# A change to a kernel

A Trainium2 kernel in Tile. Each change is traced through the code before it is run; then its result is given, and at the end why.

## The inputs

From the reference program:

~~~python
kernel_name = 'mk_adaln_d1_jaxref_r4_076eb0'
~~~

The reference program's inputs, by name, type and shape:

~~~text
L0_attn_hidden_states: float32 [2, 1024, 1024]
L0_attn_Wqkv: float32 [3072, 1024]
L0_attn_q_ln_w: float32 [1024]
L0_attn_q_ln_b: float32 [1024]
L0_attn_k_ln_w: float32 [1024]
L0_attn_k_ln_b: float32 [1024]
L0_attn_Wout: float32 [1024, 1024]
L0_ffn_Wg: float32 [2752, 1024]
L0_ffn_Wu: float32 [2752, 1024]
L0_ffn_Wd: float32 [1024, 2752]
L0_ffn_ag: float32 [2752]
L0_ffn_au: float32 [2752]
L0_ffn_ad: float32 [1024]
L0_c: float32 [2, 1024]
L0_wmod: float32 [1024, 6144]
~~~

## The kernel

This version passes the check below. Parts that the changes do not touch are left out, as marked.

~~~python
import itertools
from contextlib import ExitStack
import numpy as np
import concourse.bass as bass
import concourse.tile as tile
from concourse import mybir
from concourse.bass import ds, ts
from concourse.masks import make_identity
from concourse._compat import with_exitstack
FP = mybir.dt.float32
AF = mybir.ActivationFunctionType
ALU = mybir.AluOpType
PSUM = bass.MemoryType.PSUM
DRAM = bass.MemoryType.DRAM
P = 128
H = 32
HD = 32
CLIP = 8.0
EPS = 1e-5
# ... lines 20 to 50 left out
):
    nc = tc.nc
    B, S, D = x.shape
    INTER = wg_t.shape[1]
    KC = D // P
    NT = S // P
    NIC = (INTER + P - 1) // P
    NMOD = wmod.shape[1] // D
    HALF = D // 2
    const = ctx.enter_context(tc.tile_pool(name="const", bufs=1))
    dram = ctx.enter_context(tc.tile_pool(name="dram", bufs=1, space=DRAM))
    x1_dram = [
        dram.tile([P, D], FP, tag=f"x1_{t}", name=f"x1_{t}") for t in range(B * NT)
# ... lines 64 to 66 left out
    ones = const.tile([P, P], FP, name="ones")
    nc.gpsimd.memset(ones, 1.0)
    eps_t = const.tile([P, 1], FP, name="eps_t")
# ... lines 70 to 88 left out
    vt = const.tile([P, NR], FP, name="vt")
    modt = const.tile([P, NMOD, KC, B], FP, name="modt")
    with tc.tile_pool(name="prep", bufs=1) as prep, tc.tile_pool(
        name="wmod", bufs=4
    ) as wmp, tc.tile_pool(name="prep_ps", bufs=6, space=PSUM) as pps, tc.tile_pool(
        name="prep_tp", bufs=1, space=PSUM
    ) as ptp:
        rows = prep.tile([P, P], FP, name="rows")
# ... lines 97 to 101 left out
        rest = INTER - full * P
# ... lines 103 to 160 left out
    def normalize(dst, t, small, nm):
        st = small.tile([P, 2, 6], FP, tag="st", name=f"st_{nm}")
        for j in range(2):
            nc.vector.bn_stats(st[:, j, :], t[:, ts(j, HALF)])
        mv = small.tile([P, 2], FP, tag="mv", name=f"mv_{nm}")
        nc.vector.bn_aggr(mv, st)
        sd = small.tile([P, 1], FP, tag="sd", name=f"sd_{nm}")
        nc.scalar.activation(sd, mv[:, 1:2], AF.Sqrt, bias=eps_t)
        rstd = small.tile([P, 1], FP, tag="rstd", name=f"rstd_{nm}")
        nc.vector.reciprocal(rstd, sd)
        nc.vector.tensor_scalar(dst, t, mv[:, 0:1], rstd, ALU.subtract, ALU.mult)
# ... lines 172 to 182 left out
    with tc.tile_pool(name="qkv", bufs=1) as qkvp:
        for b in range(B):
# ... lines 185 to 187 left out
            with tc.tile_pool(name="hT", bufs=1) as hp, tc.tile_pool(
                name="wq", bufs=12
            ) as wqp, tc.tile_pool(name="xin", bufs=2) as xp, tc.tile_pool(
                name="raw", bufs=2
            ) as rawp, tc.tile_pool(name="qsmall", bufs=4) as sm, tc.tile_pool(
                name="mm_ps", bufs=2, space=PSUM
            ) as mmp, tc.tile_pool(name="tp_ps", bufs=4, space=PSUM) as tpp:
                hT = hp.tile([P, KC, S], FP, tag="hT", name=f"hT_{b}")
                for t in range(NT):
                    xt = xp.tile([P, D], FP, tag="xt", name=f"xt_{b}_{t}")
# ... lines 198 to 243 left out
            with tc.tile_pool(name="wo", bufs=1) as wop, tc.tile_pool(
                name="att", bufs=3
            ) as ap_, tc.tile_pool(name="tok", bufs=2) as tkp, tc.tile_pool(
                name="asmall", bufs=4
            ) as sm, tc.tile_pool(name="sc_ps", bufs=2, space=PSUM) as scp, tc.tile_pool(
                name="pt_ps", bufs=2, space=PSUM
            ) as ptp, tc.tile_pool(name="av_ps", bufs=2, space=PSUM) as avp:
# ... lines 251 to 259 left out
                        sums = sm.tile([P, H], FP, tag="sums", name=f"sums_{b}_{qt}")
# ... lines 261 to 286 left out
                def turned(qt, h, p):
                    pT = ap_.tile([P, NT, P], FP, tag="pT", name=f"pT_{b}_{qt}_{h}")
                    for g in range(0, qt + 1, 4):
                        n = min(4, qt + 1 - g)
                        tp = ptp.tile([P, 4, P], FP, tag="tp", name=f"pt_{b}_{qt}_{h}_{g}")
                        for j in range(n):
                            nc.tensor.transpose(tp[:, j, :], p[:, ts(g + j, P)], ident)
                        if (g // 4 + h) % 2 == 0:
                            nc.vector.tensor_copy(pT[:, g : g + n, :], tp[:, 0:n, :])
                        else:
                            nc.scalar.copy(pT[:, g : g + n, :], tp[:, 0:n, :])
                    return pT
# ... lines 299 to 335 left out
                units = [(qt, h) for qt in range(NT) for h in range(H)]
# ... lines 337 to 351 left out
    with tc.tile_pool(name="ffn", bufs=1) as fp, tc.tile_pool(name="fsmall", bufs=3) as sm:
# ... lines 353 to 355 left out
        with tc.tile_pool(name="xn", bufs=2) as xp, tc.tile_pool(
            name="tp2_ps", bufs=4, space=PSUM
        ) as tpp, tc.tile_pool(name="gb_ps", bufs=1, space=PSUM) as gbp:
# ... lines 359 to 361 left out
            for t in range(B * NT):
                b = t // NT
                nc.sync.dma_start(x2[t], x1_dram[t])
                xn = xp.tile([P, D], FP, tag="xn", name=f"xn_{t}")
# ... lines 366 to 374 left out
        with tc.tile_pool(name="wgu", bufs=2) as wp, tc.tile_pool(
            name="wd", bufs=2
        ) as wdp, tc.tile_pool(name="act", bufs=3) as acp, tc.tile_pool(
            name="gu_ps", bufs=2, space=PSUM
        ) as gup, tc.tile_pool(name="dn_ps", bufs=4, space=PSUM) as dnp:
# ... lines 380 to 391 left out
            for i in range(NIC):
# ... lines 393 to 408 left out
                for tb in range(B * S // 512):
# ... lines 410 to 417 left out
                    sg = acp.tile([P, 512], FP, tag="sg", name=f"sg_{i}_{tb}")
# ... lines 419 to 450 left out
):
    nc = tc.nc
    B, S, D = x.shape
    INTER = wg_t.shape[1]
    KC = D // P
    NT = S // P
    NIC = (INTER + P - 1) // P
    NMOD = wmod.shape[1] // D
    HALF = D // 2
    QB = 512
    flag = ctx.enter_context(tc.tile_pool(name="flag", bufs=1))
    bad_i = flag.tile([1, 1], mybir.dt.int32, name="bad_i")
    work = ctx.enter_context(ExitStack())
    const = work.enter_context(tc.tile_pool(name="const", bufs=1))
    dram = ctx.enter_context(tc.tile_pool(name="dram", bufs=1, space=DRAM))
    x1_dram = [
        dram.tile([P, D], FP, tag=f"x1_{t}", name=f"x1_{t}") for t in range(B * NT)
    ]
    hop_dram = [
        [dram.tile([P, 7, KC // 2, P], FP, tag=f"hop_{b}_{j}", name=f"hop_{b}_{j}") for j in range(NT // 2)]
        for b in range(B)
    ]
    qk_dram = [
        [dram.tile([P, KC, S], FP, tag=f"qk_{b}_{r}", name=f"qk_{b}_{r}") for r in range(2)]
        for b in range(B)
    ]
    v_dram = [dram.tile([P, NT, D], FP, tag=f"v_{b}", name=f"v_{b}") for b in range(B)]
    ao_dram = [
# ... lines 479 to 484 stand in the diff
            for b in range(B)
        ]
        for n in ("sum", "rec")
    )
    NSB = INTER // (4 * P)
    REST = [(r, min(P, INTER - r)) for r in range(NSB * 4 * P, INTER, P)]
    assert len(REST) == 2 and REST[0][1] == P and REST[1][1] <= 64 and B == 2
    NJ = NT // 2
    h2_dram = [
        [dram.tile([P, KC, 2, P], FP, tag=f"h2_{b}_{j}", name=f"h2_{b}_{j}") for j in range(NJ)]
        for b in range(B)
    ]
    bop_dram = {
        o: dram.tile([P, 7, NJ, 2, P], FP, tag=f"bop_{o}", name=f"bop_{o}") for o in OUTER
    }
    wd_dram = {
        o: dram.tile([P, NSB, 2, HALF], FP, tag=f"wdop_{o}", name=f"wdop_{o}")
        for o in ("T1", "T2", "T3", "T4")
    }
    AOUT = ("A11", "A12", "S2", "S1", "S3", "S4", "A22")
    act_dram = {
        q: dram.tile([P, NSB, 2, 2, HALF], FP, tag=f"act_{q}", name=f"act_{q}") for q in AOUT
    }
    rest_dram = [
        dram.tile([P, B, NJ, 2, P], FP, tag=f"actr_{r}", name=f"actr_{r}") for r in range(2)
# ... lines 510 to 512 left out
    ones = const.tile([P, P], FP, name="ones")
    nc.gpsimd.memset(ones, 1.0)
    eps_t = const.tile([P, 1], FP, name="eps_t")
    nc.gpsimd.memset(eps_t, EPS)
    kw = const.tile([P, NT, H], FP, name="kw")
    with tc.tile_pool(name="kwp", bufs=1) as kwp:
        for span, e, h0, h1 in ((128, 7, 0, 4), (256, 6, 4, 8), (QB, 4, 8, H)):
# ... lines 520 to 531 left out
    R_QW = B * KC
    R_QB, R_KW, R_KB, R_AD = R_QW + KC, R_QW + 2 * KC, R_QW + 3 * KC, R_QW + 4 * KC
    R_AG = R_AD + KC
    R_AU = R_AG + NIC
    NR = R_AU + NIC
    vt = const.tile([P, NR], FP, name="vt")
    modt = const.tile([P, NMOD, KC, B], FP, name="modt")
# ... lines 539 to 575 left out
    def mod_load(pool, eng, g, k, n0):
        wm = pool.tile([P, 1024], FP, tag="wm", name=f"wm_{g}_{k}_{n0}")
        tc.keep_in_program_order(eng.dma_start(wm, wmod[ts(k, P), ds(g * GC + n0 * 512, 1024)]))
        return wm
    early = ctx.enter_context(ExitStack())
    qpools = [
        early.enter_context(tc.tile_pool(name=n, bufs=k))
        for n, k in (("a", 2), ("w", 1), ("raw", 4), ("part", 1), ("qs", 1), ("xin", 2), ("qsmall", 2))
    ]
    with tc.tile_pool(name="prep", bufs=1) as prep, tc.tile_pool(
        name="wmod", bufs=2 * KC
    ) as wmp, tc.tile_pool(name="prep_ps", bufs=1, space=PSUM) as pps:
# ... lines 588 to 598 left out
        )
        mps = pps.tile([P, 512], FP, name="mps")
        for k in range(KC):
            for n in range(2):
# ... lines 603 to 608 stand in the diff
            nc.scalar.dma_start(rows[r : r + KC, :], v.rearrange("(k p) -> k p", p=P))
        full = INTER // P
        rest = INTER - full * P
        for r, v, at in ((R_AG, ag, 0), (R_AU, au, 64)):
            nc.scalar.dma_start(
                rows[r : r + full, :], v[0 : full * P].rearrange("(k p) -> k p", p=P)
            )
            if rest:
                nc.scalar.dma_start(
                    rows[r + full : r + full + 1, at : at + rest], v[full * P : INTER].rearrange("(o p) -> o p", o=1)
                )
        vps = pps.tile([P, P], FP, name="vps")
        nc.tensor.transpose(vps, rows, ident)
        nc.vector.tensor_copy(vt, vps[:, 0:NR])
        nc.vector.tensor_scalar_mul(vt[:, R_QW : R_QB + KC], vt[:, R_QW : R_QB + KC], SCALE)
    def spread(dst, m, b, small, psum_tile, ks=None):
        for j, k in enumerate(range(KC) if ks is None else ks):
            dg = small.tile([P, P], FP, tag="dg", name=f"dg_{m}_{b}_{k}")
            nc.vector.tensor_scalar_mul(dg, ident, modt[:, m, k, b : b + 1])
            tc.keep_in_program_order(
# ... lines 629 to 635 stand in the diff
            st = small.tile([P, 2, 6], FP, tag=f"st{m}", name=f"st_{nm}_{m}")
# ... lines 637 to 656 stand in the diff
            self.at, self.nt = 0, 0
        def pair(self):
            self.at ^= 1
            return self.b[self.at], self.b[1 - self.at]
        def turn(self):
            self.nt = (self.nt + 1) % (len(self.b) - 2)
            return self.b[2 + self.nt]
    SEVEN = (
        ("x", "A11", "B11", "P1"), ("y", "A12", "B21", "P2"), ("x", "S2", "T2", "U2"),
        ("y", "S1", "T1", "P5"), ("x", "S3", "T3", "U3"), ("y", "S4", "B22", "P53"),
        ("x", "A22", "T4", "U6"),
# ... lines 668 to 670 left out
    SLOT = {q: i for i, q in enumerate(("A11", "A12", "S3", "A22", "S1", "S2", "S4"))}
    def sums_a(a, e0, e1):
        v = {q: a[:, i] for q, i in SLOT.items()}
        e0.tensor_add(v["S1"], v["S3"], v["A22"])
# ... lines 675 to 695 stand in the diff
            first = q in ("P1", "P2", "P5")
            for j in range(KC // 2):
                matmul(
# ... lines 699 to 714 stand in the diff
    def column(t, r):
        return lambda k: t[:, r + k : r + k + 1]
    class Todo:
        def __init__(self, banks):
            self.banks, self.list = banks, []
        def add(self, go):
            self.list.append(go)
        def run(self, n):
            for _ in range(min(n, len(self.list))):
                self.list.pop(0)(self.banks.turn())
                yield TURN
        def places(self, q0, n):
            order = [q for _, _, _, q in SEVEN]
            def between(q):
# ... lines 729 to 779 stand in the diff
                part_t = {}
                def read(q, bank):
                    if q in ("P1", "U2", "P5"):
                        part_t[q] = partp.tile([P, 512], FP, tag=q, name=f"{q}_{b}_{part}_{j}")
                        nc.scalar.copy(part_t[q], bank)
                        return
                    m, n = QUAD[q]
                    dst = raws[m][:, ts(n, HALF)]
                    if q == "U6":
                        nc.vector.tensor_scalar(dst, bank, CLIP, -CLIP, ALU.min, ALU.max)
# ... lines 790 to 809 stand in the diff
                                    qk_dram[b][part][:, :, ds(2 * j * P, 2 * P)],
                                    qs.rearrange("p k m t -> p k (m t)"),
                                )
                        todo.add(go)
    def behind(ins, first):
        tc.add_manual_dep(
            ins.ins, first.ins.name,
# ... lines 817 to 819 left out
    settled = set()
    def attention(b, pools, adder, banks):
        chp, prp, rsp, scp, avp = pools
        groups = [(qb, k) for qb in range(S // QB) for k in range(KC)]
        units = [(qb, k, jb) for qb, k in groups for jb in range(4 * qb + 4)]
        chunks = {}
        acc = {}
        def chunk(i):
            if i < len(groups) and i not in chunks:
# ... lines 829 to 832 left out
                vc = chp.tile([P, NT, P], FP, tag="cv", name=f"cv_{b}_{i}")
                nc.sync.dma_start(qc, qk_dram[b][0][:, k, ds(qb * QB, QB)])
# ... lines 835 to 837 left out
        def scores(qb, k, jb):
# ... lines 839 to 845 left out
            for half in (1, 0):
# ... lines 847 to 851 left out
                for g in range(2):
                    r0 = (2 * half + g) * HD
                    ins = matmul(
# ... lines 855 to 878 left out
        def weigh(qb, k, jb, ps):
# ... lines 880 to 883 left out
            if jb == 0:
                acc[0] = avp.tile([P, QB], FP, tag="av", name=f"av_{b}_{k}_{qb}")
                acc[1] = ps
            vs = chunks[qb * KC + k][2][:, jb, :]
            for g in range(4):
                matmul(
                    acc[0][ts(g, HD), ds(off, n)], vs[:, ts(g, HD)], ps[g // 2][:, g % 2, 0:n],
                    start=(jb == 0), stop=(jb == last),
                )
            if jb == last:
                ao = rsp.tile([P, QB], FP, tag="ao", name=f"aot_{b}_{k}_{qb}")
                nc.scalar.copy(ao, acc[0])
                nc.sync.dma_start(ao_dram[b][qb][:, k, :], ao)
            if jb:
# ... lines 898 to 908 stand in the diff
            nc.sync.dma_start(
                sum_dram[b][qb][4 * k : 4 * k + 4, :], rs.rearrange("(g r) q -> g r q", g=4)[:, 0, :]
            )
            if k == KC - 1:
                reciprocals(qb)
        def reciprocals(qb):
# ... lines 915 to 917 left out
            nc.vector.reciprocal(rc, rc)
# ... lines 919 to 921 left out
            settled.add((b, qb))
        def width(u):
            qb, k, jb = u
            return (qb + 1) * QB - max(qb * QB, jb * P)
        def us(u):
            return (0.2 + width(u) / 512) * SLOW.get(u[1], 1.0)
# ... lines 928 to 934 stand in the diff
            if due and due[0][0] == i:
                settle(*due.pop(0)[1:])
                yield 1.2
            if i >= LAG and queue:
# ... lines 939 to 945 stand in the diff
        a = d = 0.0
        live = True
        for us in itertools.chain([0.0], att):
            a += us
            while live and d / dense_us < a / att_us + lead:
                us = next(dense, -1.0)
                if us is None:
                    break
                live = us >= 0.0
                d += us
        for _ in dense:
            pass
    def alone(dense):
        for _ in dense:
            pass
    def inner_b(o, block, j, pool, eng):
        v = block.rearrange("p (q c) h t -> p q c h t", q=2)
        b11, b12, b21, b22 = v[:, 0, :, 0], v[:, 0, :, 1], v[:, 1, :, 0], v[:, 1, :, 1]
        t_ = pool.tile([P, 4, 2, P], FP, tag="inner", name=f"inner_{o}_{j}", bufs=2)
        eng.tensor_sub(t_[:, 0], b12, b11)
        eng.tensor_sub(t_[:, 1], b22, t_[:, 0])
        eng.tensor_sub(t_[:, 2], b22, b12)
        eng.tensor_sub(t_[:, 3], b21, t_[:, 1])
        to = bop_dram[o]
        for r, src_ in ((0, b11), (1, b21), (2, b22)):
            nc.sync.dma_start(to[:, r, j], src_)
        nc.sync.dma_start(to[:, 3:7, j], t_)
    def down_weights(s, pool):
        w = pool.tile([P, 4, D], FP, tag="wdr", name=f"wdr_{s}")
        nc.sync.dma_start(w, wd_t[ds(s * 4 * P, 4 * P), :].rearrange("(j p) e -> p j e", p=P))
        B11, B12, B21, B22 = (
            w[:, 2 * kh : 2 * kh + 2, ts(n, HALF)] for kh, n in ((0, 0), (0, 1), (1, 0), (1, 1))
        )
        ot = pool.tile([P, 4, 2, HALF], FP, tag="wdo", name=f"wdo_{s}")
        nc.vector.tensor_sub(ot[:, 0], B12, B11)
        nc.vector.tensor_sub(ot[:, 1], B22, ot[:, 0])
        nc.vector.tensor_sub(ot[:, 2], B22, B12)
        nc.vector.tensor_sub(ot[:, 3], B21, ot[:, 1])
        for r, o in enumerate(("T1", "T2", "T3", "T4")):
            nc.sync.dma_start(wd_dram[o][:, s], ot[:, r])
    def down_operand(o, l, c):
        if o in wd_dram:
            return wd_dram[o][:, :, l, ts(c, 256)]
# ... lines 989 to 995 stand in the diff
        ga = gap_.tile([P, D], FP, tag="ga", name=f"ga_{b}_{js[0]}")
# ... lines 997 to 1003 stand in the diff
            for g in range(4):
                nc.sync.dma_start(
                    rb[ts(g, HD)],
                    rec_dram[b][qb].rearrange("(k g) q -> g k q", g=4)[g][:, ds(y0, 2 * P)].partition_broadcast(HD),
                )
            a = {
                q: ap_.tile(
                    [P, KC // 2, P], FP, tag=q, name=f"ao{q}_{b}_{j}",
                    bufs=2 if q in ("A21", "A22") else None,
                )
                for q in ("A11", "A12", "A21", "A22", "S1", "S2", "S4")
            }
            for m, kh, q, eng in (
                (1, 1, "A22", nc.vector), (1, 0, "A21", nc.gpsimd), (0, 0, "A11", nc.vector), (0, 1, "A12", nc.gpsimd),
            ):
                nc.sync.dma_start(a[q], ao_dram[b][qb][:, ds(kh * 4, 4), ds(y0 + m * P, P)])
                eng.tensor_mul(a[q], a[q], rb[:, ds(kh * 4, 4), ts(m, P)])
            nc.vector.tensor_add(a["S1"], a["A21"], a["A22"])
            nc.vector.tensor_sub(a["S2"], a["S1"], a["A11"])
            a["S3"] = a["A21"]
            nc.gpsimd.tensor_sub(a["S3"], a["A11"], a["A21"])
            nc.gpsimd.tensor_sub(a["S4"], a["A12"], a["S2"])
            return a
        for j in js:
            while (b, 2 * j * P // QB) not in settled:
                yield None
            qts = (2 * j, 2 * j + 1)
            a = operand(j)
            xs = []
            for m in range(2):
                xr = tkp.tile([P, D], FP, tag="xr", name=f"xr_{b}_{qts[m]}")
                nc.sync.dma_start(xr, x[b, ts(qts[m], P), :])
                xs.append(xr)
            part_t = {}
            def read(q, bank):
                if q in ("P1", "U2", "P5"):
                    part_t[q] = partp.tile([P, 512], FP, tag=q, name=f"o{q}_{b}_{j}")
                    nc.scalar.copy(part_t[q], bank)
# ... lines 1042 to 1044 left out
                if q == "U6":
                    nc.vector.tensor_mul(yg, ga[:, ts(n, HALF)], bank)
                else:
                    nc.vector.tensor_add(yg, part_t[MATE[q]], bank)
# ... lines 1049 to 1087 stand in the diff
        nc.vector.tensor_sub(t1, lo1, t1)
        nc.vector.tensor_sub(t2, hi1, t1)
        nc.gpsimd.tensor_sub(t3, hi1, lo1)
        nc.gpsimd.tensor_sub(t4, t4, t2)
        for o, v, eng in (
            ("T2", t2, nc.vector), ("T1", t1, nc.vector), ("T3", t3, nc.gpsimd),
            ("B22", hi1, nc.vector), ("T4", t4, nc.gpsimd),
        ):
            inner_b(o, v, j, inner_pool, eng)
    ATT_US, QKV_US, OUT_US, REST_US = 218.0, 365.0, 123.0, 62.0
    def halves(half, jb):
        return (nc.vector, nc.gpsimd)[half]
    def mostly(half, jb):
        return nc.gpsimd if half and jb % 2 else nc.vector
    def rest_weights(pool):
        w = [pool.tile([P, KC, P], FP, name=f"restw{r}") for r in range(3)]
        (r0, n0), (r1, n1) = REST
        nc.gpsimd.memset(w[2], 0.0)
        for dst, src_, r, n in (
            (w[0], wg_t, r0, n0), (w[1], wu_t, r0, n0),
            (w[2][:, :, 0:n1], wg_t, r1, n1), (w[2][:, :, 64 : 64 + n1], wu_t, r1, n1),
# ... lines 1109 to 1120 stand in the diff
                for k in range(KC):
# ... lines 1122 to 1129 stand in the diff
            )
            nc.vector.scalar_tensor_tensor(
                ac[:, 0], ps[1], vt[:, R_AU + ib : R_AU + ib + 1], sg[:, 0], ALU.mult, ALU.mult
            )
            nc.vector.scalar_tensor_tensor(
                ac[64 : 64 + n1, 1], ps[2][64 : 64 + n1],
                vt[64 : 64 + n1, R_AU + ib + 1 : R_AU + ib + 2], sg[64 : 64 + n1, 1], ALU.mult, ALU.mult,
            )
            nc.sync.dma_start(rest_dram[0][:, b, j], ac[:, 0].rearrange("p (h t) -> p h t", h=2))
# ... lines 1139 to 1149 stand in the diff
                AHEAD = 5
                loaded = [mod_load(wmr, nc.sync, *pieces[i]) for i in range(AHEAD)]
                def late(todo, part, j):
                    per = -(-len(pieces) // NT)
                    first = ((part - 1) * (NT // 2) + j) * per
                    for i in range(first, min(first + per, len(pieces))):
                        def go(bank, i=i):
                            g, k, n0 = pieces[i]
                            if i + AHEAD < len(pieces):
# ... lines 1159 to 1168 stand in the diff
                att.enter_context(tc.tile_pool(name=n, bufs=k, side="right"))
                for n, k in (("chunk", 2), ("prob", 6), ("rs", 1))
            ] + [
# ... lines 1172 to 1180 stand in the diff
                st.enter_context(tc.tile_pool(name=n, bufs=k))
                for n, k in (("oga", 1), ("ao", 1), ("tok", 4), ("opart", 1))
            ]
# ... lines 1184 to 1214 stand in the diff
        nc.vector.tensor_scalar(least_r, least_r, RS_MIN, None, ALU.is_ge)
        nc.vector.tensor_mul(most, most, least_r)
        nc.vector.tensor_reduce(low, most, mybir.AxisListType.X, ALU.min)
        lows = fps.tile([1, P], FP, name="lows")
# ... lines 1219 to 1224 left out
    STAGES = (
        ("A11", "B11", None, "X"), ("A12", "B21", "X", "C"), ("S2", "T2", "X", "X"),
        ("S1", "T1", None, "Z"), ("S3", "T3", "X", "X"), ("S4", "B22", "T", "T"),
        ("A22", "T4", "X", "X"),
    )
    CHAIN = tuple((c_, qa, qb_, q) for c_, qa, qb_, q in SEVEN)
    def merge(q, bank, to, frm, part_t, pool, nm):
        if q in ("P1", "U2", "P5"):
            m, n = {"P1": (0, 0), "U2": (0, 1), "P5": (1, 1)}[q]
            part_t[q] = pool.tile(list(bank.shape), FP, tag=f"{nm[0]}{q}", name=f"{nm}_{q}")
            if frm is None:
                nc.scalar.copy(part_t[q], bank)
            else:
                nc.vector.tensor_add(part_t[q], frm(m, n), bank)
# ... lines 1239 to 1246 left out
    with tc.tile_pool(name="ff_ps", bufs=8, space=PSUM) as fps:
        with tc.tile_pool(name="wab", bufs=1) as wap, tc.tile_pool(name="wlast", bufs=1) as wlp, tc.tile_pool(
            name="bst", bufs=6
        ) as bsp, tc.tile_pool(
            name="wis", bufs=2
        ) as wip, tc.tile_pool(name="res", bufs=1) as rep_, tc.tile_pool(
            name="fpart", bufs=1
        ) as ptp, tc.tile_pool(name="asum", bufs=1) as asp:
            for s in range(NSB):
# ... lines 1256 to 1262 left out
                for mat, w_t in (("g", wg_t), ("u", wu_t)):
                    o = W[mat]
                    o["A22"] = wlp.tile([P, 4, 2, P], FP, tag=f"{mat}A22", name=f"w{mat}A22_{s}")
# ... lines 1266 to 1274 left out
                    nc.gpsimd.tensor_sub(o["S3"], o["A11"], o["S3"])
# ... lines 1276 to 1294 left out
                for n_, (oa, ob, frm, to) in enumerate(STAGES):
                    ins = {}
                    for mat in ("g", "u"):
# ... lines 1298 to 1304 left out
                        ins[mat] = dict(
                            A11=a11, A12=a12, A22=a22, S1=si[:, 0], S2=si[:, 1], S3=si[:, 2], S4=si[:, 3]
                        )
                    bank = {
# ... lines 1309 to 1312 left out
                    part = {"g": {}, "u": {}}
                    tiles = {
                        mat: (None if frm is None else result(mat, frm), result(mat, to)) for mat in ("g", "u")
                    }
                    for c_, qa, qb_, q in CHAIN:
                        bt = bsp.tile([P, NJ, 2, P], FP, tag="bt", name=f"bt_{s}_{n_}_{q}")
                        nc.sync.dma_start(bt, bop_dram[ob][:, INNER.index(qb_)])
                        for mat in ("g", "u"):
                            ps = bank[mat, c_]
# ... lines 1322 to 1327 left out
                            f_, t_ = tiles[mat]
# ... lines 1329 to 1357 left out
        with tc.tile_pool(name="aq", bufs=2) as aqp, tc.tile_pool(name="wdq", bufs=1) as wdp, tc.tile_pool(
            name="wdt", bufs=1
        ) as wtp, tc.tile_pool(
            name="ais", bufs=2
        ) as aip, tc.tile_pool(name="dres", bufs=1) as drp, tc.tile_pool(
            name="dpart", bufs=1
        ) as dpp, tc.tile_pool(name="fin", bufs=3) as fnp, tc.tile_pool(name="fsmall", bufs=2) as sm, tc.tile_pool(
            name="drest", bufs=1
        ) as dlp:
# ... lines 1367 to 1369 left out
            for b in range(B):
                gb.append(dlp.tile([P, D], FP, name=f"gb{b}"))
            res = {}
            def finish(x_, b, n, i):
                c_ = res[x_, i]
                for th in range(2):
                    ps = fps.tile([P, 512], FP, tag="ff", name=f"dr_{x_}_{i}_{th}")
# ... lines 1377 to 1394 left out
                nc.vector.tensor_sub(wt["T1"], wt["B12"], wt["B11"])
                nc.vector.tensor_sub(wt["T2"], wt["B22"], wt["T1"])
                nc.gpsimd.tensor_sub(wt["T3"], wt["B22"], wt["B12"])
                nc.gpsimd.tensor_sub(wt["T4"], wt["B21"], wt["T2"])
# ... lines 1399 to 1474 left out
def kernel(**inputs):
# ... lines 1476 to 1478 left out
    arrays, args = {}, []
    for name, transposed in _INS:
# ... lines 1481 to 1483 left out
        args.append(
            nc.dram_tensor(
# ... lines 1486 to 1494 left out
~~~

## The check

Each version is built for the chip and then run in the instruction-level simulator with its race detector on. The run must end, and the outputs must be finite and agree with the reference within bounds. A version can fail by a data race, a semaphore race, a deadlock, NaN or inf, wrong values, a read of memory that it has not written, or a refusal by the build. The simulator fills memory that was never written with NaN and refuses most reads of bytes that still belong to an earlier tile. Tile gives a tile its slot at its first write; tiles of one tag take their slots in the order in which the code first writes them, while other ready work may be reordered; a deadlock over slots is found when the kernel is built.

## Change 1, to the kernel above

~~~diff
--- before.py
+++ after.py
@@ -479,6 +479,9 @@
         [dram.tile([P, KC, QB], FP, tag=f"ao_{b}_{qb}", name=f"ao_{b}_{qb}") for qb in range(S // QB)]
         for b in range(B)
     ]
+    wt_dram = [
+        dram.tile([P, 4, KC // 2, HALF], FP, tag=f"wt_{r}", name=f"wt_{r}") for r in range(3)
+    ]
     sum_dram, rec_dram = (
         [
             [dram.tile([H, QB], FP, tag=f"{n}_{b}_{qb}", name=f"{n}_{b}_{qb}") for qb in range(S // QB)]
@@ -603,6 +606,7 @@
                 mod_product(mps, wms[k][n], k, 2 * n)
         mtp = pps.tile([P, 4, P], FP, name="mtp")
         mod_vectors(0, mps, prep, mtp)
+        tc.keep_in_program_order(nc.scalar.preload_act_table_set("natural_log_exp_and_others"))
         rows = prep.tile([P, P], FP, name="rows")
         nc.vector.memset(rows, 0.0)
         for r, v in ((R_QW, q_ln_w), (R_QB, q_ln_b), (R_KW, k_ln_w), (R_KB, k_ln_b), (R_AD, ad)):
@@ -629,7 +633,7 @@
                 nc.tensor.matmul(psum_tile[:, ts(j, P)], ones, dg, start=True, stop=True)
             )
         nc.vector.tensor_copy(dst, psum_tile)
-    def normalize(tiles, small, nm):
+    def normalize(tiles, outs, small, nm):
         n = len(tiles)
         mv = small.tile([P, n, 2], FP, tag="mv", name=f"mv_{nm}")
         for m, t in enumerate(tiles):
@@ -637,20 +641,30 @@
             for j in range(2):
                 nc.vector.bn_stats(st[:, j, :], t[:, ts(j, HALF)])
             nc.vector.bn_aggr(mv[:, m, :], st)
-        sd = small.tile([P, n], FP, tag="sd", name=f"sd_{nm}")
-        nc.scalar.activation(sd, mv[:, :, 1], AF.Sqrt, bias=eps_t)
+        ve = small.tile([P, n], FP, tag="ve", name=f"ve_{nm}")
+        nc.vector.tensor_scalar_add(ve, mv[:, :, 1], EPS)
+        lv = small.tile([P, n], FP, tag="lv", name=f"lv_{nm}")
+        nc.scalar.activation(lv, mv[:, :, 1], AF.Ln, bias=eps_t)
         rstd = small.tile([P, n], FP, tag="rstd", name=f"rstd_{nm}")
-        nc.vector.reciprocal(rstd, sd)
-        for m, t in enumerate(tiles):
-            nc.vector.tensor_scalar(t, t, mv[:, m, 0:1], rstd[:, m : m + 1], ALU.subtract, ALU.mult)
-    STEP = 4.0
+        nc.scalar.activation(rstd, lv, AF.Exp, scale=-0.5)
+        fix = small.tile([P, n], FP, tag="fix", name=f"fix_{nm}")
+        nc.vector.tensor_mul(fix, rstd, rstd)
+        nc.vector.tensor_mul(fix, fix, ve)
+        nc.vector.tensor_scalar(fix, fix, -0.5, 1.5, ALU.mult, ALU.add)
+        nc.vector.tensor_mul(rstd, rstd, fix)
+        for m, (t, o) in enumerate(zip(tiles, outs)):
+            nc.vector.tensor_scalar(o, t, mv[:, m, 0:1], rstd[:, m : m + 1], ALU.subtract, ALU.mult)
+    MM = 0.9
     LAG = 2
     SLOW = {0: 1.6, 1: 1.2}
     TURN = 0.6
+    pinned = [False]
+    def in_order(ins):
+        return tc.keep_in_program_order(ins) if pinned[0] else ins
     def matmul(*args, **kw_):
-        return nc.tensor.matmul(*args, **kw_)
+        return in_order(nc.tensor.matmul(*args, **kw_))
     def transpose(*args, **kw_):
-        return nc.tensor.transpose(*args, **kw_)
+        return in_order(nc.tensor.transpose(*args, **kw_))
     class Banks:
         def __init__(self, pool, n, nm):
             self.b = [pool.tile([P, 512], FP, tag=f"bank{i}", name=f"{nm}_bank{i}") for i in range(n)]
@@ -675,21 +689,26 @@
         e0.tensor_sub(v["S2"], v["S1"], v["A11"])
         e1.tensor_sub(v["S3"], v["A11"], v["S3"])
         e1.tensor_sub(v["S4"], v["A12"], v["S2"])
-    def weights_b(pool, w, nm):
+    def weights_b(pool, w, nm, sums=None, made=False):
         bt = {
             q: pool.tile([P, KC // 2, HALF], FP, tag=f"w{q}", name=f"w{q}_{nm}")
             for q in ("B11", "B21", "T3", "B22", "T1", "T2", "T4")
         }
         for q, kh, n in (("B11", 0, 0), ("B21", 1, 0), ("T3", 0, 1), ("B22", 1, 1)):
-            nc.sync.dma_start(
-                bt[q], w[ds(kh * D // 2, D // 2), ds(n * HALF, HALF)].rearrange("(k p) f -> p k f", p=P)
-            )
-        nc.gpsimd.tensor_sub(bt["T1"], bt["T3"], bt["B11"])
-        nc.vector.tensor_sub(bt["T2"], bt["B22"], bt["T1"])
-        nc.gpsimd.tensor_sub(bt["T3"], bt["B22"], bt["T3"])
-        nc.gpsimd.tensor_sub(bt["T4"], bt["B21"], bt["T2"])
+            if q != "T3" or not made:
+                nc.sync.dma_start(
+                    bt[q], w[ds(kh * D // 2, D // 2), ds(n * HALF, HALF)].rearrange("(k p) f -> p k f", p=P)
+                )
+        if not made:
+            nc.gpsimd.tensor_sub(bt["T1"], bt["T3"], bt["B11"])
+            nc.vector.tensor_sub(bt["T2"], bt["B22"], bt["T1"])
+            nc.gpsimd.tensor_sub(bt["T3"], bt["B22"], bt["T3"])
+            nc.gpsimd.tensor_sub(bt["T4"], bt["B21"], bt["T2"])
+        if sums is not None:
+            for r, q in ((2, "T2"), (1, "T1"), (3, "T3"), (0, "T4")):
+                nc.sync.dma_start(*((bt[q], sums[:, r]) if made else (sums[:, r], bt[q])))
         return bt
-    def seven(a, bt, x, y, read, between):
+    def seven(a, bt, x, y, read, between, grain):
         fresh = {"x": True, "y": True}
         for c_, qa, qb_, q in SEVEN:
             bank = x if c_ == "x" else y
@@ -699,16 +718,18 @@
                     bank, a(qa, j), bt[qb_][:, j, :],
                     start=(first and j == 0), stop=(j == KC // 2 - 1), skip_group_check=True,
                 )
+                if j % grain == grain - 1 and j < KC // 2 - 1:
+                    yield grain * MM
             read(q, bank)
-            yield STEP
+            yield grain * MM
             yield from between(q)
-    def turned(tile_, t_bank, dst, mul, add, g):
+    def turned(tile_, t_bank, dst, mul, add, g, shared=True):
         tp = t_bank.rearrange("p (j c) -> p j c", j=4)
         for j in range(4):
             transpose(tp[:, j, :], tile_[:, ts(4 * g + j, P)], ident)
         for j in range(4):
             k = 4 * g + j
-            if j % 2 == 0:
+            if j % 2 == 0 or not shared:
                 nc.vector.tensor_scalar(dst(k), tp[:, j, :], mul(k), add(k), ALU.mult, ALU.add)
             else:
                 nc.scalar.activation(dst(k), tp[:, j, :], AF.Identity, scale=mul(k), bias=add(k))
@@ -729,51 +750,49 @@
                 if order.index(q) >= q0:
                     yield from self.run(n)
             return between
-    def projections(b, pools, banks, late=None, extra=None):
+    def tokens(b, j, todo, ap_, xp, sm):
+        a = ap_.tile([P, 7, KC // 2, P], FP, tag="a", name=f"a_{b}_0_{j}")
+        xs = []
+        for m in range(2):
+            xt = xp.tile([P, D], FP, tag="xt", name=f"xt_{b}_{j}_{m}", bufs=2)
+            nc.scalar.dma_start(xt, x[b, ts(2 * j + m, P), :])
+            xs.append(xt)
+        normalize(xs, xs, sm, f"x{b}_{j}")
+        for m in range(2):
+            for g in range(2):
+                def go(bank, m=m, g=g):
+                    q = (("A11", "A12"), ("S3", "A22"))[m][g]
+                    turned(
+                        xs[m], bank, lambda k: a[:, SLOT[q], k % 4, :],
+                        lambda k: modt[:, 1, k, b : b + 1], lambda k: modt[:, 0, k, b : b + 1], g,
+                    )
+                    if (m, g) == (1, 1):
+                        sums_a(a, nc.vector, nc.gpsimd)
+                        nc.sync.dma_start(hop_dram[b][j], a)
+                todo.add(go)
+        return a
+    def projections(b, pools, banks, places, late=None, extra=None):
         ap_, wp_, rawp, partp, qsp, xp, sm = pools
         todo = Todo(banks)
         made = {}
-        def load_tokens(j):
-            xs = []
-            for m in range(2):
-                xt = xp.tile([P, D], FP, tag="xt", name=f"xt_{b}_{j}_{m}")
-                nc.scalar.dma_start(xt, x[b, ts(2 * j + m, P), :])
-                xs.append(xt)
-            return xs
-        def tokens(j):
-            a = ap_.tile([P, 7, KC // 2, P], FP, tag="a", name=f"a_{b}_0_{j}")
-            xs = load_tokens(j)
-            normalize(xs, sm, f"x{b}_{j}")
-            for m in range(2):
-                for g in range(2):
-                    def go(bank, m=m, g=g):
-                        q = (("A11", "A12"), ("S3", "A22"))[m][g]
-                        turned(
-                            xs[m], bank, lambda k: a[:, SLOT[q], k % 4, :],
-                            lambda k: modt[:, 1, k, b : b + 1], lambda k: modt[:, 0, k, b : b + 1], g,
-                        )
-                        if (m, g) == (1, 1):
-                            sums_a(a, nc.vector, nc.gpsimd)
-                            nc.sync.dma_start(hop_dram[b][j], a)
-                    todo.add(go)
-            made[j] = a
-        tokens(0)
+        if b == 0:
+            made[0] = tokens(b, 0, todo, ap_, xp, sm)
         for part in range(3):
-            bt = weights_b(wp_, wqkv_t[:, ts(part, D)], f"{b}_{part}")
+            bt = weights_b(wp_, wqkv_t[:, ts(part, D)], f"{b}_{part}", wt_dram[part], b > 0)
             for j in range(NT // 2):
                 xb, yb = banks.pair()
-                if part == 0:
+                if b == 0 and part == 0:
                     yield from todo.run(len(todo.list) if j == 0 else 0)
                     a = made.pop(j)
                     if j + 1 < NT // 2:
-                        tokens(j + 1)
+                        made[j + 1] = tokens(b, j + 1, todo, ap_, xp, sm)
                 else:
                     a = ap_.tile([P, 7, KC // 2, P], FP, tag="a", name=f"a_{b}_{part}_{j}")
                     nc.sync.dma_start(a, hop_dram[b][j])
                     if late is not None:
                         late(todo, part, j)
                 if extra is not None:
-                    extra(part * (NT // 2) + j)
+                    extra(todo, part * (NT // 2) + j)
                 raws = [
                     rawp.tile([P, D], FP, tag="raw", name=f"raw_{b}_{part}_{j}_{m}") for m in range(2)
                 ]
@@ -790,20 +809,23 @@
                     else:
                         nc.vector.tensor_add(dst, part_t[MATE[q]], bank)
                         nc.vector.tensor_scalar(dst, dst, CLIP, -CLIP, ALU.min, ALU.max)
-                yield from seven(lambda q, i: a[:, SLOT[q], i, :], bt, xb, yb, read, todo.places(2, 2))
-                yield from todo.run(len(todo.list))
+                yield from seven(
+                    lambda q, i: a[:, SLOT[q], i, :], bt, xb, yb, read, todo.places(2, places), KC // 2
+                )
+                if b == 0:
+                    yield from todo.run(len(todo.list))
                 if part == 2:
                     for m in range(2):
                         nc.sync.dma_start(v_dram[b][:, 2 * j + m, :], raws[m])
                     continue
-                normalize(raws, sm, f"qk{b}_{part}_{j}")
+                normalize(raws, raws, sm, f"qk{b}_{part}_{j}")
                 qs = qsp.tile([P, KC, 2, P], FP, tag="qs", name=f"qs_{b}_{part}_{j}")
                 r_w, r_b = ((R_QW, R_QB), (R_KW, R_KB))[part]
                 for m in range(2):
                     for g in range(2):
                         def go(bank, m=m, g=g, raws=raws, qs=qs, r_w=r_w, r_b=r_b, part=part, j=j):
                             turned(
-                                raws[m], bank, lambda k: qs[:, k, m, :], column(vt, r_w), column(vt, r_b), g
+                                raws[m], bank, lambda k: qs[:, k, m, :], column(vt, r_w), column(vt, r_b), g, b == 0
                             )
                             if (m, g) == (1, 1):
                                 nc.sync.dma_start(
@@ -898,11 +920,11 @@
                 for half in range(2):
                     dst = acc[1][half][:, :, ds(off, n)]
                     adder(half, jb).tensor_add(dst, dst, ps[half][:, :, 0:n])
-        def settle(qb, k):
+        def settle(qb, k, ps):
             sm = banks.turn()
             for g in range(4):
                 matmul(
-                    sm[ts(g, HD), :], ones[:, 0:HD], acc[1][g // 2][:, g % 2, :], start=True, stop=True
+                    sm[ts(g, HD), :], ones[:, 0:HD], ps[g // 2][:, g % 2, :], start=True, stop=True
                 )
             rs = rsp.tile([P, QB], FP, tag="rs", name=f"rs_{b}_{k}_{qb}")
             nc.vector.tensor_copy(rs, sm)
@@ -928,7 +950,7 @@
         chunk(0)
         chunk(1)
         queue, due = [], []
-        for i, u in enumerate(units + [None] * (LAG + 1)):
+        for i, u in enumerate(units + [None] * (LAG + 2)):
             if u is not None:
                 queue.append((*u, scores(*u)))
                 yield us(u)
@@ -939,7 +961,7 @@
                 qb, k, jb, ps = queue.pop(0)
                 weigh(qb, k, jb, ps)
                 if jb == 4 * qb + 3:
-                    due.append((i + 1, qb, k))
+                    due.append((i + 2, qb, k, acc[1]))
                     chunk(qb * KC + k + 2)
                 yield us((qb, k, jb))
     def together(att, dense, att_us, dense_us, lead):
@@ -989,7 +1011,7 @@
         kh, n = {"B11": (0, 0), "B21": (1, 0), "B22": (1, 1)}[o]
         rows_ = wd_t[0 : NSB * 4 * P, :].rearrange("(s m l p) e -> m l p s e", m=2, l=2, p=P)
         return rows_[kh, l][:, :, ds(n * HALF + c * 256, 256)]
-    def output(b, js, pools, banks, bt):
+    def output(b, js, pools, banks, bt, todo, keep):
         gap_, ap_, tkp, partp, hbp, sm = pools
         while (b, 2 * js[0] * P // QB) not in settled:
             yield None
@@ -997,7 +1019,6 @@
         for n in range(2):
             spread(ga[:, ts(n, HALF)], 2, b, sm, banks.turn(), range(4 * n, 4 * n + 4))
             yield TURN
-        todo = Todo(banks)
         def operand(j):
             qb, y0 = 2 * j * P // QB, 2 * j * P % QB
             rb = ap_.tile([P, KC, 2 * P], FP, tag="rb", name=f"rb_{b}_{j}")
@@ -1049,39 +1070,35 @@
                     nc.gpsimd.tensor_mul(yg, yg, ga[:, ts(n, HALF)])
                 nc.gpsimd.tensor_add(xs[m][:, ts(n, HALF)], xs[m][:, ts(n, HALF)], yg)
             xb, yb = banks.pair()
-            yield from seven(lambda q, i: a[q][:, i, :], bt, xb, yb, read, todo.places(3, 1))
-            yield from todo.run(len(todo.list))
+            yield from seven(lambda q, i: a[q][:, i, :], bt, xb, yb, read, todo.places(3, 1), 2)
             for m in range(2):
                 nc.sync.dma_start(x1_dram[b * NT + qts[m]], xs[m])
             xn = []
             for m in range(2):
                 t_ = tkp.tile([P, D], FP, tag="xn", name=f"xn_{b}_{qts[m]}", bufs=2)
-                nc.gpsimd.tensor_copy(t_, xs[m])
                 xn.append(t_)
-            normalize(xn, sm, f"f{b}_{j}")
-            h2 = hbp.tile([P, KC, 2, P], FP, tag="h2", name=f"h2t_{b}_{j}")
+            normalize(xs, xn, sm, f"f{b}_{j}")
+            h2 = keep(b, j)
             for m in range(2):
                 for g in range(2):
                     def go(bank, m=m, g=g, xn=xn, h2=h2):
                         turned(
                             xn[m], bank, lambda k: h2[:, k, m, :],
-                            lambda k: modt[:, 4, k, b : b + 1], lambda k: modt[:, 3, k, b : b + 1], g,
+                            lambda k: modt[:, 4, k, b : b + 1], lambda k: modt[:, 3, k, b : b + 1], g, False,
                         )
                     todo.add(go)
             def rest(bank, h2=h2, j=j):
                 nc.sync.dma_start(h2_dram[b][j], h2)
-                made_h2.add((b, j))
                 if b == 0:
                     inner_b("B11", h2[:, 0 : KC // 2], j, hbp, nc.vector)
                     inner_b("B21", h2[:, KC // 2 :], j, hbp, nc.vector)
             todo.add(rest)
-        yield from todo.run(len(todo.list))
-    made_h2 = set()
-    def second_batch(j, pool, inner_pool):
+    def second_batch(j, pool, inner_pool, h1=None):
         h0 = pool.tile([P, KC, 2, P], FP, tag="h0", name=f"h0_{j}")
-        h1 = pool.tile([P, KC, 2, P], FP, tag="h1", name=f"h1_{j}")
         nc.sync.dma_start(h0, h2_dram[0][j])
-        nc.sync.dma_start(h1, h2_dram[1][j])
+        if h1 is None:
+            h1 = pool.tile([P, KC, 2, P], FP, tag="h1", name=f"h1_{j}")
+            nc.sync.dma_start(h1, h2_dram[1][j])
         oo = pool.tile([P, 2, KC // 2, 2, P], FP, tag="oo", name=f"oo_{j}")
         t1, t4, lo1, hi1 = h0[:, 0 : KC // 2], h0[:, KC // 2 :], h1[:, 0 : KC // 2], h1[:, KC // 2 :]
         t2, t3 = oo[:, 0], oo[:, 1]
@@ -1109,12 +1126,15 @@
         ):
             nc.sync.dma_start(dst, src_[:, ds(r, n)].rearrange("(k p) f -> p k f", p=P))
         return w
-    def rest_rows(pairs, rest_w, pool, psp):
+    def rest_rows(pairs, rest_w, pool, psp, kept={}):
         n1 = REST[1][1]
         ib = 4 * NSB
         for b, j in pairs:
-            hl = pool.tile([P, KC, 2 * P], FP, tag="hl", name=f"hl_{b}_{j}", bufs=2)
-            nc.sync.dma_start(hl, h2_dram[b][j].rearrange("p k h t -> p k (h t)"))
+            if (b, j) in kept:
+                hl = kept[b, j].rearrange("p k h t -> p k (h t)")
+            else:
+                hl = pool.tile([P, KC, 2 * P], FP, tag="hl", name=f"hl_{b}_{j}", bufs=2)
+                nc.sync.dma_start(hl, h2_dram[b][j].rearrange("p k h t -> p k (h t)"))
             ps = []
             for r in range(3):
                 bank = psp.tile([P, 512], FP, tag="rp", name=f"rest_{b}_{j}_{r}")[:, 0:256]
@@ -1122,8 +1142,8 @@
                     matmul(bank, rest_w[r][:, k, :], hl[:, k, :], start=(k == 0), stop=(k == KC - 1))
                 ps.append(bank)
                 yield 3.4
-            sg = pool.tile([P, 2, 256], FP, tag="rsg", name=f"rsg_{b}_{j}", bufs=2)
-            ac = pool.tile([P, 2, 256], FP, tag="rac", name=f"rac_{b}_{j}", bufs=2)
+            sg = pool.tile([P, 2, 256], FP, tag="rsg", name=f"rsg_{b}_{j}")
+            ac = pool.tile([P, 2, 256], FP, tag="rac", name=f"rac_{b}_{j}")
             nc.scalar.activation(sg[:, 0], ps[0], AF.Silu, scale=vt[:, R_AG + ib : R_AG + ib + 1])
             nc.scalar.activation(
                 sg[64 : 64 + n1, 1], ps[2][0:n1], AF.Silu, scale=vt[0:n1, R_AG + ib + 1 : R_AG + ib + 2]
@@ -1139,11 +1159,14 @@
             nc.sync.dma_start(
                 rest_dram[1][0:n1, b, j], ac[64 : 64 + n1, 1].rearrange("p (h t) -> p h t", h=2)
             )
+    late_pools = ctx.enter_context(ExitStack())
     with ExitStack() as att:
         with early as st:
             with tc.tile_pool(name="bank0", bufs=1, space=PSUM) as bp, tc.tile_pool(
                 name="wmr", bufs=6
-            ) as wmr, tc.tile_pool(name="mrw", bufs=1) as mrw, tc.tile_pool(name="wdp", bufs=1) as wdp:
+            ) as wmr, tc.tile_pool(name="mrw", bufs=1) as mrw, tc.tile_pool(name="wdp", bufs=1) as wdp, tc.tile_pool(
+                name="next", bufs=1
+            ) as nxp:
                 banks = Banks(bp, 8, "q0")
                 sums = {g: banks.b.pop() for g in range(1, NMOD // 2)}
                 pieces = [(g, k, n0) for k in range(KC) for g in sums for n0 in (0, 2)]
@@ -1159,10 +1182,12 @@
                                 loaded.append(mod_load(wmr, nc.sync, *pieces[i + AHEAD]))
                             mod_product(sums[g], loaded.pop(0), k, n0)
                         todo.add(go)
-                def extra(n):
+                def extra(todo, n):
                     if n % 2 and n // 2 < NSB:
                         down_weights(n // 2, wdp)
-                alone(projections(0, qpools, banks, late, extra))
+                    if n >= NT:
+                        tokens(1, n - NT, todo, nxp, nxp, qpools[-1])
+                alone(projections(0, qpools, banks, 2, late, extra))
                 for g, ps in sums.items():
                     mod_vectors(g, ps, mrw, banks.turn().rearrange("p (r c) -> p r c", r=4))
             apools = [
@@ -1172,9 +1197,10 @@
                 att.enter_context(tc.tile_pool(name=n, bufs=k, space=PSUM))
                 for n, k in (("sc_ps", 1), ("av_ps", 1))
             ]
-            with tc.tile_pool(name="bank1", bufs=1, space=PSUM) as bp:
-                banks = Banks(bp, 3, "q1")
-                together(attention(0, apools, halves, banks), projections(1, qpools, banks), ATT_US, QKV_US, 0.02)
+            bankp = late_pools.enter_context(tc.tile_pool(name="bank1", bufs=1, space=PSUM, side="right"))
+            banks = Banks(bankp, 3, "q1")
+            pinned[0] = True
+            together(attention(0, apools, halves, banks), projections(1, qpools, banks, 1), ATT_US, QKV_US, 0.02)
         with ExitStack() as st:
             wop = st.enter_context(tc.tile_pool(name="wo", bufs=1))
             opools = [
@@ -1184,31 +1210,41 @@
             osm = st.enter_context(tc.tile_pool(name="osmall", bufs=2))
             hbp = st.enter_context(tc.tile_pool(name="hb", bufs=1))
             opools += [hbp, osm]
-            with tc.tile_pool(name="bank2", bufs=1, space=PSUM) as bp:
-                banks = Banks(bp, 3, "o0")
-                bt = weights_b(wop, wout_t, "o")
-                together(
-                    attention(1, apools, mostly, banks),
-                    itertools.chain(
-                        output(0, range(NJ), opools, banks, bt), output(1, range(NJ // 2), opools, banks, bt)
-                    ),
-                    ATT_US, 1.5 * OUT_US, 0.05,
-                )
+            todo = Todo(banks)
+            kept = {}
+            def keep(b, j):
+                pool, tag = (rest_pool, "h1") if (b, j) == (1, NJ - 1) else (hbp, "h2")
+                kept[b, j] = pool.tile([P, KC, 2, P], FP, tag=tag, name=f"h2t_{b}_{j}")
+                return kept[b, j]
+            bt = weights_b(wop, wout_t, "o")
+            together(
+                attention(1, apools, mostly, banks),
+                itertools.chain(
+                    output(0, range(NJ), opools, banks, bt, todo, keep),
+                    output(1, range(NJ // 2), opools, banks, bt, todo, keep),
+                ),
+                ATT_US, 1.5 * OUT_US, -0.08,
+            )
             att.close()
-            with tc.tile_pool(name="rest", bufs=1, side="right") as rest_pool, tc.tile_pool(
-                name="bank3", bufs=1, space=PSUM
-            ) as bp, tc.tile_pool(name="rest_ps", bufs=4, space=PSUM) as rps:
-                rest_w = rest_weights(rest_pool)
-                for j in range(NJ // 2):
-                    second_batch(j, rest_pool, hbp)
-                together(
-                    output(1, range(NJ // 2, NJ), opools, Banks(bp, 4, "o1"), bt),
-                    rest_rows([(0, j) for j in range(NJ)] + [(1, j) for j in range(NJ // 2)], rest_w, rest_pool, rps),
-                    OUT_US / 2, REST_US, 0.05,
-                )
-                for j in range(NJ // 2, NJ):
-                    second_batch(j, rest_pool, hbp)
-                alone(rest_rows([(1, j) for j in range(NJ // 2, NJ)], rest_w, rest_pool, rps))
+            rest_pool = st.enter_context(tc.tile_pool(name="rest", bufs=1, side="right"))
+            rps = st.enter_context(tc.tile_pool(name="rest_ps", bufs=4, space=PSUM))
+            rest_w = rest_weights(rest_pool)
+            def rows(pairs):
+                return rest_rows(pairs, rest_w, rest_pool, rps, {k: v for k, v in kept.items() if k in late_rows})
+            late_rows = ((1, NJ - 2), (1, NJ - 1))
+            alone(rows([(0, 0), (0, 1)]))
+            together(
+                rows([(0, 2)]), output(1, range(NJ // 2, NJ), opools, banks, bt, todo, keep), 10.3, OUT_US / 2, 0.0
+            )
+            alone(rows([(0, 3), (1, 0)]))
+            together(rows([(1, 1)]), todo.run(len(todo.list)), 10.3, 3.0, 0.0)
+            alone(rows(late_rows))
+            for j in (NJ - 2, NJ - 1):
+                second_batch(j, rest_pool, hbp, kept[1, j])
+            for j in range(NJ - 2):
+                second_batch(j, rest_pool, hbp)
+        late_pools.close()
+        pinned[0] = False
     with tc.tile_pool(name="low", bufs=1) as flp, tc.tile_pool(name="low_ps", bufs=1, space=PSUM) as fps:
         low = flp.tile([P, 1], FP, name="low")
         nc.vector.tensor_scalar(most, most, RS_MAX, None, ALU.is_le)
~~~

### Trace

1. The hunks in order.
 - `wt_dram`: three DRAM tiles [P,4,KC//2,HALF].
 - An activation-table preload before `rows`.
 - `normalize(tiles, outs, ...)`: Sqrt and reciprocal become Ln, Exp and a Newton step, with new tags `ve`, `lv`, `fix`.
 - `MM` replaces `STEP`; `pinned`/`in_order` wrap matmul and transpose.
 - `weights_b` gains `sums` and `made`.
 - `seven` gains `grain`; `turned` gains `shared`.
 - `tokens` moves out of `projections`; batch 1 tokens are made during batch 0's part 2 through pool `next`.
 - `settle` gets `ps`; it is due at `i + 2`, and the loop is one longer.
 - `output` takes a shared `todo` and `keep`; both `todo.run(len(todo.list))` lines are gone.
 - `second_batch` and `rest_rows` accept kept tiles; `rsg`/`rac` lose `bufs=2`.
 - Bank pool `bank1` is shared and PSUM-right; the tail is rescheduled.

2. `normalize`. Ln reads `mv[:, :, 1]` with bias `eps_t`; Exp of -0.5 times that gives 1/sqrt(var+eps). Then `fix = 1.5 - 0.5*rstd^2*ve`, with `ve = var + EPS`, is one Newton step. The Trainium skill states that `natural_log_exp_and_others` holds both exp and ln. `ve`, `lv`, `rstd` and `fix` are each written before they are read. The values are right.

3. `weights_b`. For batch 0, T1 reads T3 (holding B12), T2 reads T1, T3 becomes B22-B12, T4 reads T2, then the stores go r=2,1,3,0. For batch 1 the same r values load T2, T1, T3, T4, and B11, B21, B22 come from `w`. The writer is `wt_dram[part]` in batch 0, emitted earlier, under the same tile. Closed.

4. `hop_dram[1][j]`. `extra(todo, n)` calls `tokens(1, n - NT, ...)` for n >= NT. The literal rows (0,3), (1,0) and `range(NJ - 2)` beside late rows (1,NJ-2), (1,NJ-1) fit NJ=4, so NT=8 and n=8..11 gives j=0..3. Its four `go` items are all run by the end of each j, by `todo.places` inside `seven` or else by `if b == 0: yield from todo.run(len(todo.list))`. Every hop tile of batch 1 has a writer before `projections(1)` loads it. It needs modt rows 0 and 1, which belong to g=0.

5. Batch 1 projections no longer drain. `todo.places(2, 1)` runs one item after each of the indices 2..6, five per `seven`; each j of parts 0 and 1 adds four. Part 2, j=0 empties the list. Nothing is lost.

6. `settle` delay. Let the last unit of a group be L, weighed at i=L+2, settled at i=L+4 after `scores(L+4)`. Prob pairs then live are the accumulator F, L+1 (the next accumulator), L+2, L+3 and L+4: five. The old code already needed four at once; the `jb` = 0 tiles, here F and L+1, have tags of their own with `bufs=2`, and the six buffers of tag `p` are three pairs, for L+2, L+3 and L+4. For N units the last settle is due at N+3; the loop runs N+LAG+2 = N+4 trips, 0..N+3. The captured `acc[1]` keeps the right tile after `acc[1]` is rebound. Closed.

7. PSUM. The `att` pools leave room for `bank1` with three banks, as before. After `att.close()`, `rest_ps` takes four and `bank1` keeps three, seven of eight. `late_pools.close()` comes after `st` is left.

8. The shared `todo` in `output`. Is it emptied before its products are read? Each j adds four `go` plus `rest`, five items. `todo.places(3, 1)` runs one item where `order.index(q) >= 3`: P5, P53, U3, U6, four per `seven`. The drains at the end of the j and of the generator are removed. So one item is left behind per j.

9. Counting with n the running pair number: `output(0)` gives n=0..3, `output(1, range(2))` gives 4 and 5, the later call gives 6 and 7. Pair n adds items 5n..5n+4, with `rest` at 5n+4. `seven` of n=0 finds nothing; `seven` of n runs items 4(n-1)..4n-1. After n=1, items 0..3 are done; after n=4, 0..15; after n=7, 0..27.

10. Does that lag close a cycle on `xn`, which has `bufs=2`? The m=1 `xn` of n=2 needs item 8, run in `seven` of n=3. That `seven` needs its `xr` tiles, taken from the four slots after n=1's normalize, which is already possible. At n=6, m=1 needs item 28, run in the tail. None of the PE work pinned in front of these depends on the blocked write, so no cycle is visible.

11. Now the readers of `h2_dram`. Its only printed writer is in `rest`: `nc.sync.dma_start(h2_dram[b][j], h2)`.
 - (0,2): n=2, item 14, run in `seven` of n=4.
 - (0,3): item 19, `seven` of n=5.
 - (1,0): item 24, `seven` of n=7, before `alone(rows([(0, 3), (1, 0)]))`.
 - (1,1): n=5, item 29. Only items 0..27 have run when `output` ends, so items 28 (its last `go`) and 29 remain.

12. The next line is `together(rows([(1, 1)]), todo.run(len(todo.list)), 10.3, 3.0, 0.0)`. Does the dense side go first? The first trip has `us = 0.0`, a=0, d=0, and the test `d / dense_us < a / att_us + lead` is 0 < 0, false. Nothing of `todo.run` is emitted. The second trip advances `rest_rows` first. `kept` as passed holds only `late_rows`, (1,2) and (1,3), so (1,1) takes the else branch: `nc.sync.dma_start(hl, h2_dram[b][j]...)`. That load, and the first eight matmuls, are emitted before the first yield of 3.4. Only then are items 28 and 29 run.

13. Could something else have written `h2_dram[1][1]` or run the todo? `settle` takes only `banks.turn()`; `Todo.run` is called only by `places` and the explicit tail line. The load stands before the only write in the program, so Tile has no write for it to depend on, and the DRAM tile is unwritten.

14. Kept tiles otherwise: (1,2) holds the single `h2` slot, (1,3) the `h1` tag of `rest_pool`; both are written by the full `todo.run` before `alone(rows(late_rows))`. `second_batch` for them precedes the new `h1` tiles. These close.

15. Weighing: the read of `h2_dram[1][1]` before its first write follows from emission order alone, on every schedule. It should show as a read of memory never written, either refused or met as NaN through `hl`. Less certain is what `in_order` returns to `ins = matmul(`, which the printed lines do not show. The forecast is a failure by an unwritten read.

Verdict before the run: it reads memory that it has not written, or goes out of bounds (chance of passing: 9 in 100).

### Result

The version produced NaN or inf.

~~~text
NonfiniteError: h2_1_1_114 has 262144 nan elements, 100%
~~~

## Trying a fix

Steps 11 and 12 found it: `h2_1_1` is `h2_dram[1][1]`, and 262144 is all of its 128·8·2·128 elements. `rows([(1, 1)])` loads it before queued items 28 and 29. A repair must emit those two, the transpose and the store, first.

~~~diff
--- before.py
+++ after.py
@@ -1238,4 +1238,5 @@
             )
             alone(rows([(0, 3), (1, 0)]))
+            alone(todo.run(2))
             together(rows([(1, 1)]), todo.run(len(todo.list)), 10.3, 3.0, 0.0)
             alone(rows(late_rows))
~~~

Items 28 and 29 now precede the load of `h2_dram[1][1]`, so Tile sees the store first. The remaining ten items still run beside `rows([(1, 1)])`, and all are finished before `late_rows` and `second_batch`. No tile is added, and the two items only free `xn` and `h2` sooner. The other loads have their stores in front of them. What remains is a later fault that the NaN stop hid. Chance of passing: 80 in 100.

The patched version passed the check.

The passing run confirms that emitting items 28 and 29 first closes the fault, and that nothing behind the NaN stop fails; the patched version was not run on a chip. The patch cures it. The `hl` load needs item 29 anyway and item 29 needs item 28, so the patch adds no order that this row pair does not need. The literal 2 is tied to the present counts: another `NJ` or another `places` count would need it recounted.

## Why change 1 failed

The code decides this: Tile takes dependencies from the order in which the code emits accesses, so a load emitted before the only store of a DRAM tile has no write to wait for. The checker's NaN fill only shows it.

In the earlier kernel (1,1) was the last pair of its `output` call, and the `yield from todo.run(len(todo.list))` at the end of `output` ran its `rest`.

By the code a chip would be harmed: the matmuls take whatever that DRAM held (not run).

The trace in hindsight. The forecast was right about the failure and its cause; the check reported the unwritten read as NaN, which step 15 allowed for. Steps 9, 11 and 12 decided it, and their counts hold. One false step: 13 says "`Todo.run` is called only by `places` and the explicit tail line"; `projections` also calls `todo.run`, on its own `Todo`, so the conclusion stands. Step 8's "one item is left behind per j" is loose: n=0 leaves five, as step 9 counts. Its "drains at the end of the j" is loose too: the removed drain in the loop stood after `seven`, before that j's own items were added. Step 6 on the six `prob` buffers rests on left-out lines of `scores`, and step 4's modt rows on `mod_vectors`, also left out. That a run took place settles the slot-deadlock doubts of steps 6 and 10: the build found none.

To carry over. When a change removes drains of a deferred-work list, count items added against items run per round, and check that every deferred write is emitted before the first read that needs it.
